# A change to a kernel

A Trainium2 kernel in raw Bass. Each change is traced through the code before it is run; then its result is given, and at the end why.

## The inputs

From the reference program:

~~~python
kernel_name = 'mk_lm_tower_d1_tok_ids768_r4_e644d3'
~~~

The reference program's inputs, by name, type and shape:

~~~text
x: int32 [8, 512]
L0_tok_weight: float32 [8000, 192]
L0_attn_ln1_w: float32 [192]
L0_attn_ln1_b: float32 [192]
L0_attn_ln2_w: float32 [192]
L0_attn_ln2_b: float32 [192]
L0_attn_decay: float32 [192]
L0_attn_first: float32 [192]
L0_attn_Wk_a: float32 [192, 192]
L0_attn_Wv_a: float32 [192, 192]
L0_attn_Wr_a: float32 [192, 192]
L0_attn_Wo_a: float32 [192, 192]
L0_attn_Wk_f: float32 [768, 192]
L0_attn_Wv_f: float32 [192, 768]
L0_attn_Wr_f: float32 [192, 192]
L0_ffn_in_weight: float32 [768, 192]
L0_ffn_in_bias: float32 [768]
L0_ffn_out_weight: float32 [768, 192]
~~~

## The kernel

This version passes the check below. Parts that the changes do not touch are left out, as marked.

~~~python
from contextlib import ExitStack
import concourse.bass as bass
from concourse import mybir
F32 = mybir.dt.float32
F32R = mybir.dt.float32r
I32 = mybir.dt.int32
U32 = mybir.dt.uint32
ALU = mybir.AluOpType
ACT = mybir.ActivationFunctionType
P = 128
EPS = 1e-5
M_START = -1e38
def tower(nc, x, table, ln1_w, ln1_b, ln2_w, ln2_b, decay, first, Wk, Wv, Wr, Wo, Wkf, Wvf, Wrf,
          w_in, b_in, w_out, out):
    B, T = x.shape
    VOCAB, C = table.shape
    HID = Wkf.shape[0]
    NT = T // P
    NH = HID // P
    CB = C - P
    PAIRS = B // 2
    assert T == 512 and P < C <= P + 64 and CB == 64 and HID % P == 0 and B % 2 == 0
    QKV = 5
    H0_SLOTS = 3
    steps = range(-2, PAIRS + 1)
    def has(p):
        return 0 <= p < PAIRS
    CHUNKS = {"qkv": QKV, "mix": NH + 2, "ffn": NH}
    norms = []
    for s in steps:
        for kind, p in (("qkv", s + 1), ("mix", s - 1), ("ffn", s - 1)):
# ... lines 32 to 42 left out
    token_outs = [("attn", 0, 0)]
    for p in range(PAIRS):
        token_outs += [("attn", p, 1), ("chan", p, 0), ("chan", p, 1), ("ffn", p, 0)]
        if has(p + 1):
            token_outs.append(("attn", p + 1, 0))
# ... lines 48 to 54 stand in the diff
        def sem(name):
            return ctx.enter_context(nc.semaphore(name))
        ident = sb("ident", [P, P])
        vec_rows = sb("vec_rows", [5 + NH, C])
        vec_cols = sb("vec_cols", [P, 2, 5])
        b_in_col = sb("b_in_col", [P, NH])
        wu = sb("wu", [P, 2, 2])
        bias_qkv = sb("bias_qkv", [P, QKV])
        bias_half = sb("bias_half", [P, QKV])
        bias_kf = sb("bias_kf", [P, NH])
        minus_half = sb("minus_half", [P, 2 * NT])
        qkv_w = sb("qkv_w", [P, 4, QKV * P], F32R)
        kf_w = sb("kf_w", [P, 4, HID], F32R)
        in_w = sb("in_w", [P, 4, HID], F32R)
        rf_w = sb("rf_w", [P, 4, C], F32R)
# ... lines 70 to 79 left out
        h0 = sb("h0", [P, H0_SLOTS, 2, NT, C])
        resid = sb("resid", [P, 2, NT, C])
# ... lines 82 to 104 left out
        def stage(m, c):
            at = taken[0]
            taken[0] += m * c
            return spare[:, at:at + m * c].rearrange("p (m c) -> p m c", c=c)
        nat_qkv = stage(QKV, C)
# ... lines 110 to 121 left out
        ps_t = ctx.enter_context(nc.psum_tensor("ps_t", [P, 2, T], F32))
        ps_c = ctx.enter_context(nc.psum_tensor("ps_c", [P, 4, T], F32))
# ... lines 124 to 127 left out
        lnb_in = sem("lnb_in")
        nat_qkv_in = sem("nat_qkv_in")
        nat_wo_in = sem("nat_wo_in")
        nat_rf_in = sem("nat_rf_in")
        nat_kf_in = sem("nat_kf_in")
# ... lines 133 to 138 stand in the diff
        h0_cleared = sem("h0_cleared")
        rows_ready = sem("rows_ready")
        edges_ready = sem("edges_ready")
        prep_filled = sem("prep_filled")
        prep_high = sem("prep_high")
        prep_low = sem("prep_low")
# ... lines 145 to 172 left out
        z_ready = sem("z_ready")
        act_step = sem("act_step")
# ... lines 175 to 177 left out
        prep = []
        for m in range(0, QKV, 2):
            prep.append(("split", qkv_w, nat_qkv, m, [P] * min(2, QKV - m), 0))
        prep.append(("wo", None, nat_wo, 0, [P, CB], None))
        prep.append(("rf", rf_w, nat_rf, 0, [P, CB], 1))
        for m in range(0, NH, 2):
            prep.append(("split", kf_w, nat_kf, m, [P, P], 1))
        for m in range(0, NH, 2):
            prep.append(("vf", None, nat_vf, m, [P, P], None))
        for m in range(0, NH, 2):
            prep.append(("split", in_w, nat_in, m, [P, P], None))
        SPLIT_W = {id(qkv_w): nat_qkv_in, id(kf_w): nat_kf_in, id(in_w): nat_in_in}
        PREPS = len(prep) + 2
        def prep_bank(n):
# ... lines 192 to 198 stand in the diff
            sp.dma_start(ids[:], x.rearrange("b (p j) -> p b j", j=NT)).then_inc(ids_in, 16)
            for n, v in enumerate((ln1_w, ln2_w, decay, first, ln2_b)):
                sp.dma_start(vec_rows[n:n + 1, :], v.rearrange("(a c) -> a c", a=1)).then_inc(vecs_in, 16)
            sp.dma_start(vec_rows[5:5 + NH, 0:P], b_in.rearrange("(a c) -> a c", c=P)).then_inc(vecs_in, 16)
            for m, w in enumerate((Wk, Wv, Wr)):
                sp.dma_start(nat_qkv[:, m, :], w[0:P, :]).then_inc(nat_qkv_in, 16)
            for m, half, w in ((3, 0, Wk), (3, 1, Wv), (4, 0, Wr), (4, 1, Wr)):
                sp.dma_start(nat_qkv[64 * half:64 * half + 64, m, :], w[P:C, :]).then_inc(nat_qkv_in, 16)
            sp.dma_start(ln1b_all, ln1_b.partition_broadcast(P)).then_inc(lnb_in, 16)
            sp.dma_start(ln2b_all, ln2_b.partition_broadcast(P)).then_inc(lnb_in, 16)
            for w, nat, s in ((Wo, nat_wo, nat_wo_in), (Wrf, nat_rf, nat_rf_in)):
                sp.dma_start(nat[:, 0, :], w[0:P, :]).then_inc(s, 16)
                sp.dma_start(nat[0:CB, 1, :], w[P:C, :]).then_inc(s, 16)
            sp.dma_start(nat_kf, Wkf.rearrange("(m p) c -> p m c", p=P)).then_inc(nat_kf_in, 16)
            sp.dma_start(nat_vf[:, 0, :], Wvf[0:P, :]).then_inc(nat_vf_in, 16)
# ... lines 214 to 219 stand in the diff
                    sp.dma_start(out[2 * p + q].rearrange("(p j) c -> p (j c)", j=NT),
                                 resid[:, q].rearrange("p j c -> p (j c)")).then_inc(out_stored[q], 16)
            for q in range(2):
                sp.wait_ge(out_stored[q], 16 * PAIRS)
        @block.gpsimd
        def _(pool):
# ... lines 226 to 231 left out
            def clear_rows(p):
                if p >= H0_SLOTS:
                    pool.wait_ge(res_ready, 2 * (p - H0_SLOTS) + 2)
                g.memset(h0[:, p % H0_SLOTS], 0.0).then_inc(h0_cleared, 1)
            def gather(p, q):
                b = 2 * p + q
                pool.wait_ge(h0_cleared, p + 1)
                if b == 0:
                    pool.wait_ge(rows_ready, 1)
                for j in range(NT):
                    g.indirect_dma_start(
                        out=h0[:, p % H0_SLOTS, q, j, :], out_offset=None, in_=table,
                        in_offset=bass.IndirectOffsetOnAxis(ap=rows[:, b * NT + j:b * NT + j + 1], axis=0),
                        bounds_check=VOCAB - 1, oob_is_err=False).then_inc(gathered[b], 16)
            def inv_sqrt(kind, p, q):
                e = norm_no[kind, p, q]
                k = 2 if kind == "qkv" else 1
                if e == 0:
                    pool.wait_ge(consts, 2)
                pool.wait_ge(var_ready, e + 1)
                g.tensor_tensor(rstd[:, e, 0:k, :].rearrange("p k j -> p (k j)"),
                                var_arg[:, e, 0:k, :].rearrange("p k j -> p (k j)"),
                                minus_half[:, 0:k * NT], ALU.pow).then_inc(rstd_ready, 1)
            def first_residual(p, q):
                e = norm_no["qkv", p, q]
# ... lines 257 to 259 left out
                for j in range(NT):
                    ins = g.tensor_scalar(resid[:, q, j, :], h0[:, p % H0_SLOTS, q, j, :],
                                          rstd[:, e, 0, j:j + 1], shift[:, e, 0, j:j + 1], ALU.mult, ALU.add)
                ins.then_inc(x0_ready, 1)
            def second_residual(p, q):
                pool.wait_ge(normed_ready, norm_no["mix", p, q] + 1)
                r = resid[:, q].rearrange("p j c -> p (j c)")
                g.tensor_tensor(r, r, h0[:, p % H0_SLOTS, q].rearrange("p j c -> p (j c)"),
                                ALU.add).then_inc(res_ready, 1)
            def weigh_values(p, j):
                t = tile_no(p, j)
                pool.wait_ge(e_ready, 2 * t + 2)
                if t:
                    pool.wait_ge(st_ready, 4 * t)
                v = val[:, p % 2, j, :].unsqueeze(1).to_broadcast([P, 2, T])
                g.tensor_tensor(ev[:], ex[:, 2:4, :], v, ALU.mult).then_inc(ev_ready, 1)
            def weigh_centre(p, j):
                t = tile_no(p, j)
                pool.wait_ge(w_ready, 2 * t + 2)
                g.tensor_tensor(cen[:, 0, :], cen[:, 1, :], val[:, p % 2, j, :],
                                ALU.mult).then_inc(ecv_ready, 1)
            def weigh_states(p, j, *parts):
                t = tile_no(p, j)
                for n in parts or (0, 1):
                    pool.wait_ge(st_ready, 4 * t + 2 * n + 2)
                    s = st[:, 2 * n:2 * n + 2, :]
                    g.tensor_tensor(s, s, wt[:, t % 2], ALU.mult).then_inc(sw_ready, 1)
            def square(p, q):
                n = chunk_start("mix", p, q)
                for m in range(0, NH, 2):
                    pool.wait_ge(c_freed, n + m + 1)
                    h = hid[:, q, m, :]
                    g.tensor_tensor(h, h, h, ALU.mult).then_inc(even_ready, 1)
            clear_rows(0)
            gather(0, 0)
# ... lines 295 to 325 stand in the diff
                    weigh_values(wkv, 1)
                if has(nxt) and nxt >= H0_SLOTS:
                    clear_rows(nxt)
                if has(mix):
                    inv_sqrt("ffn", mix, 0)
                if has(wkv):
                    weigh_centre(wkv, 1)
                    weigh_states(wkv, 1)
                if has(nxt) and nxt >= H0_SLOTS:
                    gather(nxt, 0)
                if has(mix):
                    inv_sqrt("ffn", mix, 1)
                if has(nxt):
                    if nxt >= H0_SLOTS:
                        gather(nxt, 1)
                    inv_sqrt("qkv", nxt, 0)
                    inv_sqrt("qkv", nxt, 1)
                if has(wkv):
                    first_residual(wkv, 0)
                    inv_sqrt("mix", wkv, 0)
        @block.scalar
        def _(act):
            a = nc.scalar
            own = [0]
            def after(ins):
                own[0] += 1
                ins.then_inc(act_step, 1)
                act.wait_ge(act_step, own[0])
            def prepare(first_item, last_item):
                for n, (kind, dst, nat, m, sizes, ln) in list(enumerate(prep))[first_item:last_item]:
                    bank = prep_bank(n)
# ... lines 357 to 359 left out
                    cols = sum(sizes)
                    if kind == "split" or kind == "rf":
                        if kind == "rf":
                            a.activation(nat_rf_t[:, 0, :], bank[:, 0:C], ACT.Identity).then_inc(act_step, 1)
                            a.activation(nat_rf_t[:, 1, :], bank[:, 256:256 + C], ACT.Identity).then_inc(act_step, 1)
                            own[0] += 2
                        at = m * P
                        sa = 1.0 if ln is None else vec_cols[:, 0, ln:ln + 1]
# ... lines 368 to 377 stand in the diff
                        own[0] += 1
                        act.wait_ge(edges_ready, 3)
                        a.activation(wo_b[0:64, 0, :], bank[64:128, 256:256 + C], ACT.Identity, scale=0.5)\
                            .then_inc(act_step, 1)
                        own[0] += 1
                        a.activation(wo_b[64:128, 1, :], bank[64:128, 256:256 + C], ACT.Identity, scale=0.5)\
                            .then_inc(prep_high, 1)
                    else:
                        a.activation(vf_w[:, m:m + 2, :], bank[:, 0:2 * C].rearrange("p (m c) -> p m c", c=C),
                                     ACT.Identity, scale=0.5).then_inc(prep_high, 1)
            def round_high(kind, p, q):
                e = norm_no[kind, p, q]
                act.wait_ge(t_filled, e + 1)
                if e >= 2:
                    act.wait_ge(c_filled, chunks_to[e - 2])
                a.activation(act_a[:, e % 2, 0, :], ps_t[:, 0], ACT.Identity).then_inc(high_ready, 1)
                a.activation(act_b[64:128, e % 2, :], ps_t[64:128, 1], ACT.Identity).then_inc(high_ready, 1)
# ... lines 395 to 401 stand in the diff
                    act.wait_ge(bias_ready, 1)
                a.activation(key[:, slot, q, :], bank[0], ACT.Identity, bias=bias_qkv[:, 0:1]).then_inc(c_freed, 1)
                act.wait_ge(c_filled, n + 2)
                a.activation(val[:, slot, q, :], bank[1], ACT.Identity, bias=bias_qkv[:, 1:2]).then_inc(c_freed, 1)
                act.wait_ge(c_filled, n + 3)
                a.activation(rec[:, slot, q, :], bank[2], ACT.Tanh, bias=bias_half[:, 2:3], scale=0.5)\
                    .then_inc(c_freed, 1)
                act.wait_ge(c_filled, n + 4)
                mine = slice(64 * q, 64 * q + 64)
                own[0] += 1
                a.activation(key[mine, slot, 2, :], bank[3][0:64], ACT.Identity, bias=bias_qkv[0:64, 3:4])\
                    .then_inc(act_step, 1)
                a.activation(val[mine, slot, 2, :], bank[3][64:128], ACT.Identity, bias=bias_qkv[64:128, 3:4])\
                    .then_inc(c_freed, 1)
                act.wait_ge(c_filled, n + 5)
                a.activation(rec[mine, slot, 2, :], bank[4][mine], ACT.Tanh, bias=bias_half[mine, 4:5], scale=0.5)\
                    .then_inc(c_freed, 1)
            def exp_steps(p, j):
                t, part = tile_no(p, j), j // 2
                act.wait_ge(d_ready, 2 * t + 1)
                a.activation(ex[:, 0:2, :], ex[:, 0:2, :], ACT.Exp, bias=wu[:, part, 0:1]).then_inc(e_ready, 1)
                act.wait_ge(d_ready, 2 * t + 2)
                a.activation(ex[:, 2:4, :], ex[:, 2:4, :], ACT.Exp).then_inc(e_ready, 1)
            def exp_weights(p, j):
                t, part = tile_no(p, j), j // 2
                act.wait_ge(w_arg, 2 * t + 1)
                a.activation(wt[:, t % 2], wt[:, t % 2], ACT.Exp).then_inc(w_ready, 1)
                act.wait_ge(w_arg, 2 * t + 2)
                a.activation(cen[:, 1, :], cen[:, 1, :], ACT.Exp, bias=wu[:, part, 1:2])\
                    .then_inc(w_ready, 1)
            def invert(p, j):
                t = tile_no(p, j)
                act.wait_ge(sum_ready, t + 1)
                d = wt[:, t % 2, 1, :]
                after(a.activation(d, d, ACT.Ln))
                a.activation(d, d, ACT.Exp, scale=-1.0).then_inc(rden_ready, 1)
# ... lines 438 to 445 left out
            def take_gate(p, q, h):
# ... lines 447 to 450 left out
                a.activation(gate[:, q, 2 * h:2 * h + 2, :].rearrange("p j c -> p (j c)"),
                             ps_c[:, (n + NH + h) % RING, 0:2 * C], ACT.Tanh, scale=0.5).then_inc(c_freed, 1)
            def take_ffn(p, q):
                n = chunk_start("ffn", p, q)
                act.wait_ge(o_filled, out_no["chan", p, q] + 2)
                for m in range(NH):
                    act.wait_ge(c_filled, n + m + 1)
                    a.activation(hid[:, q, m, :], ps_c[:, (n + m) % RING], ACT.Gelu, bias=b_in_col[:, m:m + 1])\
# ... lines 459 to 482 stand in the diff
                    own[0] += 1
                    a.activation(rf_bias_h[32:33, :].bitcast(F32R), bank[32:33, 0:C], ACT.Identity)\
                        .then_inc(prep_high, 1)
                if has(mix) and has(prj):
# ... lines 487 to 502 stand in the diff
                    exp_steps(wkv, 1)
                if has(mix):
# ... lines 505 to 511 stand in the diff
                    take_ffn(mix, 0)
                if has(wkv):
                    invert(wkv, 1)
                if has(mix):
                    round_high("ffn", mix, 1)
                    take_ffn(mix, 1)
                if has(nxt):
                    round_high("qkv", nxt, 0)
        @block.vector
        def _(dve):
            v = nc.vector
            own = [0]
            def step(ins):
                own[0] += 1
                ins.then_inc(dve_step, 1)
                return own[0]
            def after(ins):
                dve.wait_ge(dve_step, step(ins))
            def set_up():
# ... lines 531 to 537 left out
                bank = ps_c[:, 0]
                v.tensor_copy(vec_cols[:, 0, :], bank[:, 0:5]).then_inc(cols_ready, 1)
                v.tensor_copy(vec_cols[64:128, 1, :], bank[64:128, 16:21]).then_inc(cols_ready, 1)
                v.tensor_copy(vec_cols[0:64, 1, :], bank[64:128, 16:21]).then_inc(cols_ready, 1)
                v.tensor_copy(b_in_col[:], bank[:, 5:5 + NH]).then_inc(cols_ready, 1)
# ... lines 543 to 558 left out
            def prepare(first_item, last_item):
                for n, (kind, dst, nat, m, sizes, ln) in list(enumerate(prep))[first_item:last_item]:
                    bank = prep_bank(n)
                    if kind not in ("split", "rf"):
                        continue
                    dve.wait_ge(prep_high, n + 1)
                    cols, at = sum(sizes), m * P
                    sa = 1.0 if ln is None else vec_cols[:, 0, ln:ln + 1]
# ... lines 567 to 574 stand in the diff
                        if half:
                            step(ins)
                    ins.then_inc(prep_low, 1)
            def statistics(kind, p, q, src):
                e = norm_no[kind, p, q]
# ... lines 580 to 586 left out
                if kind == "qkv":
                    step(v.tensor_scalar(var_arg[:, e, 1, :], var, 1.0 + EPS, EPS * EPS, ALU.mult, ALU.add))
                v.tensor_scalar(var_arg[:, e, 0, :], var, EPS, None, ALU.add).then_inc(var_ready, 1)
            def normalise(kind, p, q, src):
                e = norm_no[kind, p, q]
                k = 2 if kind == "qkv" else 1
# ... lines 593 to 599 left out
                for j in range(NT):
                    ins = v.tensor_scalar(normed[:, e % 2, j, :], src[:, j, :], rstd[:, e, k - 1, j:j + 1],
                                          shift[:, e, k - 1, j:j + 1], ALU.mult, ALU.add)
                    if j < NT - 1:
                        step(ins)
                ins.then_inc(normed_ready, 1)
            def embed_statistics(p, q):
                dve.wait_ge(gathered[2 * p + q], 16 * NT)
                statistics("qkv", p, q, h0[:, p % H0_SLOTS, q])
            def embed_normalise(p, q):
                normalise("qkv", p, q, h0[:, p % H0_SLOTS, q])
            def split_low(kind, p, q):
                e = norm_no[kind, p, q]
                dve.wait_ge(high_ready, 2 * e + 1)
                v.tensor_tensor(act_a[:, e % 2, 1, :], ps_t[:, 0], act_a[:, e % 2, 0, :].bitcast(F32),
                                ALU.subtract).then_inc(low_ready, 1)
                dve.wait_ge(high_ready, 2 * e + 2)
                v.tensor_tensor(act_b[0:64, e % 2, :], ps_t[64:128, 1], act_b[64:128, e % 2, :].bitcast(F32),
                                ALU.subtract).then_inc(low_ready, 1)
# ... lines 619 to 621 left out
            def maxima(p, j):
                t, part, k = tile_no(p, j), j // 2, key[:, p % 2, j, :]
                w = wu[:, part, 0:1].to_broadcast([P, T])
                dve.wait_ge(c_freed, chunk_end("qkv", p, 1 if j else 0))
                if t:
                    dve.wait_ge(w_arg, 2 * t - 1)
                step(v.tensor_tensor_scan(mx[:, 1:T + 1], w, k, M_START, ALU.add, ALU.max))
                done = step(v.tensor_tensor_scan(bass.AP(mx, 2 * T, [[2 * (T + 1), P], [-1, T]]),
                                                 w, bass.AP(key, ((p % 2) * 3 + j) * T + T - 1, [[6 * T, P], [-1, T]]),
                                                 M_START, ALU.add, ALU.max))
                dve.wait_ge(dve_step, done)
                v.tensor_tensor(ex[:, 0:2, :], mx_excl, mx_incl, ALU.subtract).then_inc(d_ready, 1)
                v.tensor_tensor(ex[:, 2:4, :], k.unsqueeze(1).to_broadcast([P, 2, T]), mx_incl, ALU.subtract)\
                    .then_inc(d_ready, 1)
            def common_max(p, j):
                t, part, k = tile_no(p, j), j // 2, key[:, p % 2, j, :]
                m = cen[:, 0, :]
                if t:
                    dve.wait_ge(sum_ready, t)
                if t >= 2:
                    dve.wait_ge(z_ready, t - 1)
                after(v.tensor_tensor(m, mx[:, 0:T], mx_b[:, 1:T + 1], ALU.max))
                after(v.scalar_tensor_tensor(m, k, wu[:, part, 1:2], m, ALU.add, ALU.max))
                v.tensor_tensor(wt[:, t % 2], mx_excl, m.unsqueeze(1).to_broadcast([P, 2, T]), ALU.subtract)\
                    .then_inc(w_arg, 1)
                v.tensor_tensor(cen[:, 1, :], k, m, ALU.subtract).then_inc(w_arg, 1)
            def back(tile, offset, count):
                return bass.AP(tile[:].tensor, offset, [[tile[:].ap[0][0], P], [-1, count]])
            def scans(p, j):
                t = tile_no(p, j)
                for n, (data, base) in enumerate(((ev, 0), (ex, 2 * T))):
                    if n == 0:
                        dve.wait_ge(ev_ready, t + 1)
                    src = ev[:, 0, :] if n == 0 else ex[:, 2, :]
                    v.tensor_tensor_scan(st[:, 2 * n, 1:T], ex[:, 0, 0:T - 1], src[:, 0:T - 1], 0.0,
                                         ALU.mult, ALU.add).then_inc(st_ready, 1)
                    v.tensor_tensor_scan(back(st, (2 * n + 1) * T + T - 2, T - 1),
                                         back(ex, T + T - 1, T - 1), back(data, base + T + T - 1, T - 1), 0.0,
                                         ALU.mult, ALU.add).then_inc(st_ready, 1)
            def sums(p, j):
                t = tile_no(p, j)
                dve.wait_ge(sw_ready, 2 * t + 2)
                dve.wait_ge(ecv_ready, t + 1)
                s = st[:].rearrange("p (n d) t -> p n d t", d=2)
                after(v.tensor_tensor(wt[:, t % 2], s[:, :, 0, :], s[:, :, 1, :], ALU.add))
                v.tensor_tensor(wt[:, t % 2], wt[:, t % 2], cen[:], ALU.add).then_inc(sum_ready, 1)
            def gated(p, j):
                t = tile_no(p, j)
                dve.wait_ge(rden_ready, t + 1)
                y, r = wt[:, t % 2, 0, :], rec[:, p % 2, j, :]
                after(v.tensor_tensor(y, y, wt[:, t % 2, 1, :], ALU.mult))
                if p:
                    dve.wait_ge(o_filled, out_no["attn", p - 1, min(j, 1)] + 2)
                v.scalar_tensor_tensor(mixed[:, j, :], r, 1.0, y, ALU.add, ALU.mult).then_inc(z_ready, 1)
            def add_attention(p, q):
                n = out_no["attn", p, q]
                dve.wait_ge(x0_ready, 2 * p + q + 1)
                for h in range(2):
                    dve.wait_ge(o_filled, n + h + 1)
                    r = resid[:, q, 2 * h:2 * h + 2, :].rearrange("p j c -> p (j c)")
                    v.tensor_tensor(r, ps_o[:, h, 0:2 * C], r, ALU.add).then_inc(o_freed, 1)
                dve.wait_ge(o_freed, n + 2)
                statistics("mix", p, q, resid[:, q])
            def square(p, q):
                n = chunk_start("mix", p, q)
                for m in range(1, NH, 2):
                    dve.wait_ge(c_freed, n + m + 1)
                    h = hid[:, q, m, :]
                    v.tensor_tensor(h, h, h, ALU.mult).then_inc(odd_ready, 1)
            def add_channel_mix(p, q):
# ... lines 692 to 699 left out
                r = resid[:, q].rearrange("p j c -> p (j c)")
                v.tensor_tensor(r, r, gate[:, q].rearrange("p j c -> p (j c)"), ALU.add).then_inc(h1_ready, 1)
                dve.wait_ge(h1_ready, 2 * p + q + 1)
                statistics("ffn", p, q, resid[:, q])
            def add_ffn(p, q):
                n = out_no["ffn", p, q]
                for h in range(2):
                    dve.wait_ge(o_filled, n + h + 1)
                    r = resid[:, q, 2 * h:2 * h + 2, :].rearrange("p j c -> p (j c)")
                    v.tensor_tensor(r, ps_o[:, h, 0:2 * C], r, ALU.add).then_inc(o_freed, 1)
            def fold_channel_biases():
                dve.wait_ge(nat_kf_in, 16)
                for m in range(NH):
                    fold_bias(bias_kf, nat_kf, ln2b_all, m)
                step(v.tensor_copy(ln2b_rep[:, 0, :], vec_cols[:, 0, 4:5].to_broadcast([P, P])))
                step(v.memset(ln2b_rep[0:64, 1, :], 0.0))
                v.tensor_copy(ln2b_rep[64:128, 1, :], vec_cols[64:128, 1, 4:5].to_broadcast([64, P]))\
                    .then_inc(bias_ready, 1)
            set_up()
            set_edges()
            embed_statistics(0, 0)
            prepare(0, 1)
            embed_normalise(0, 0)
            prepare(1, 3)
            embed_statistics(0, 1)
            split_low("qkv", 0, 0)
            dve.wait_ge(lnb_in, 32)
            dve.wait_ge(nat_qkv_in, 16 * 7)
            for m in range(QKV):
# ... lines 729 to 777 stand in the diff
                    scans(wkv, 1)
# ... lines 779 to 785 stand in the diff
                if has(wkv):
                    sums(wkv, 1)
                if has(mix):
                    normalise("ffn", mix, 1, resid[:, 1])
                if has(nxt):
                    embed_statistics(nxt, 0)
                    embed_statistics(nxt, 1)
                if has(mix):
                    split_low("ffn", mix, 1)
# ... lines 795 to 802 stand in the diff
                    add_ffn(mix, 0)
                if has(wkv):
                    add_attention(wkv, 0)
                if has(nxt):
                    split_low("qkv", nxt, 0)
# ... lines 808 to 810 left out
        def _(pe):
            mm = nc.tensor.matmul
            def turn(dst, src, rows_in):
                return nc.tensor.transpose(dst, src, ident[0:rows_in, 0:rows_in])
            def prepare(first_item, last_item):
                for n, (kind, dst, nat, m, sizes, ln) in list(enumerate(prep))[first_item:last_item]:
                    bank = prep_bank(n)
                    if kind == "split":
                        sem_in = SPLIT_W[id(dst)]
# ... lines 820 to 822 left out
                    if n >= 5:
                        pe.wait_ge(prep_high, n - 1)
                        pe.wait_ge(prep_low, splits(n - 1))
                    at = 0
                    if kind == "vf":
                        for i in range(2):
                            c = slice((m + i) * P, (m + i + 1) * P)
                            turn(bank[:, i * C:i * C + P], nat[:, 0, c], P)
                            ins = turn(bank[:, i * C + P:i * C + C], nat[0:CB, 1, c], CB)
                    else:
                        for i, size in enumerate(sizes):
                            turn(bank[:, at:at + size], nat[0:size, m + i, 0:P], size)
                            ins = turn(bank[:, 256 + at:256 + at + size], nat[0:size, m + i, C - P:C], size)
                            at += size
                    ins.then_inc(prep_filled, 1)
            def transposes(kind, p, q):
                e = norm_no[kind, p, q]
                pe.wait_ge(normed_ready, e + 1)
                if e:
                    pe.wait_ge(low_ready, 2 * e)
                for j in range(NT):
                    cols = slice(j, T, NT) if kind == "qkv" else slice(j * P, (j + 1) * P)
                    turn(ps_t[:, 0, cols], normed[:, e % 2, j, 0:P], P)
                    ins = turn(ps_t[:, 1, cols], normed[:, e % 2, j, C - P:C], P)
                ins.then_inc(t_filled, 1)
            def project(kind, p, q, w, chunks):
# ... lines 849 to 852 left out
                for m in range(chunks):
                    if n + m >= RING:
                        pe.wait_ge(c_freed, n + m + 1 - RING)
                    o, c = ps_c[:, (n + m) % RING], slice(m * P, (m + 1) * P)
# ... lines 857 to 861 left out
            def gate_rows(p, q, halves=(0, 1)):
                e = norm_no["mix", p, q]
                n = chunk_start("mix", p, q) + NH
                for h in halves:
                    pe.wait_ge(c_freed, n + h + 1 - RING)
                    for i in range(2):
                        tok = slice((2 * h + i) * P, (2 * h + i + 1) * P)
                        o = ps_c[:, (n + h) % RING, i * C:(i + 1) * C]
                        high, low, b = act_a[:, e % 2, 0, tok], act_a[:, e % 2, 1, tok], act_b[:, e % 2, tok]
                        mm(o, high, rf_w[:, 0, :], start=True, stop=False)
                        mm(o, high, rf_w[:, 1, :], start=False, stop=False)
                        mm(o, low, rf_w[:, 0, :], start=False, stop=False)
                        mm(o, b, rf_w[:, 2, :], start=False, stop=False)
                        mm(o, b, rf_w[:, 3, :], start=False, stop=False)
                        ins = mm(o, rf_pick[:], rf_bias[:], start=False, stop=True)
# ... lines 877 to 883 stand in the diff
                    for i in range(2):
                        o, tok = ps_o[:, h, i * C:(i + 1) * C], slice(2 * h + i, T, NT)
                        mm(o, mixed[:, q, tok], wo_a[:], start=True, stop=False)
                        ins = mm(o, mixed[:, 2, tok], wo_b[:, q, :], start=False, stop=True)
                    ins.then_inc(o_filled, 1)
            def hidden_out(kind, p, q, w, tiles, chunk_ready):
                n = out_no[kind, p, q]
                for j in tiles:
# ... lines 892 to 895 left out
                    for m in range(NH):
                        if j == 0:
                            pe.wait_ge(*chunk_ready(m))
                        ins = mm(o, hid[:, q, m, j * P:(j + 1) * P], w[:, m, :],
                                 start=(m == 0), stop=(m == NH - 1))
                    if i == 1:
                        ins.then_inc(o_filled, 1)
# ... lines 903 to 906 left out
                hidden_out("ffn", p, q, out_w, range(NT),
                           lambda m: (c_freed, chunk_start("ffn", p, q) + m + 1))
            pe.wait_ge(consts, 1)
            pe.wait_ge(vecs_in, 16 * 6)
            turn(ps_c[:, 0, 0:5 + NH], vec_rows[:, 0:P], 5 + NH)
# ... lines 912 to 938 stand in the diff
                    o = prep_bank(len(prep))[:, 0:C]
                    mm(o, ln2b_rep[:, 0, :], nat_rf_t[:, 0, :], start=True, stop=False)
                    mm(o, ln2b_rep[:, 1, :], nat_rf_t[:, 1, :], start=False, stop=True).then_inc(prep_filled, 1)
                    pe.wait_ge(prep_low, splits(len(prep)) + 1)
# ... lines 943 to 948 stand in the diff
                if has(mix) and not has(prj):
                    transposes("mix", mix, 1)
                if has(mix):
                    project("mix", mix, 1, kf_w, NH)
                    channel_out(mix, 0)
                    gate_rows(mix, 1)
# ... lines 955 to 960 stand in the diff
                    project("ffn", mix, 1, in_w, NH)
                if has(wkv):
                    attention_out(wkv, 0)
                if has(nxt):
                    transposes("qkv", nxt, 0)
# ... lines 966 to 987 left out
~~~

## The check

Each version is built for the chip and then run in the instruction-level simulator with its race detector on. The run must end, and the outputs must be finite and agree with the reference within bounds. A version can fail by a data race, a semaphore race, a deadlock, NaN or inf, wrong values, a read of memory that it has not written, or a refusal by the build. The simulator fills memory that was never written with NaN and refuses most reads of bytes that still belong to an earlier tile.

## Change 1, to the kernel above

~~~diff
--- before.py
+++ after.py
@@ -48,7 +48,7 @@
         token_outs.append(("ffn", p, 1))
     out_no = {key: 2 * n for n, key in enumerate(token_outs)}
     def tile_no(p, j):
-        return 3 * p + (j + 1) % 3
+        return 3 * p + (0, 2, 1)[j]
     with ExitStack() as ctx:
         def sb(name, shape, dt=F32):
             return ctx.enter_context(nc.sbuf_tensor(name, shape, dt))
@@ -133,6 +133,7 @@
         nat_in_in = sem("nat_in_in")
         nat_vf_in = sem("nat_vf_in")
         out_w_in = sem("out_w_in")
+        halves_in = sem("halves_in")
         gathered = [sem(f"gathered{b}") for b in range(B)]
         out_stored = [sem(f"out_stored{q}") for q in range(2)]
         consts = sem("consts")
@@ -192,7 +193,6 @@
             return ps_c[:, n + 1] if n < 3 else ps_o[:, (n - 3) % 2]
         def splits(k):
             return sum(item[0] in ("split", "rf") for item in prep[:k])
-        PREP_SLOTS = {-1: ((5, 7), (7, 9)), 0: ((9, 11), (11, len(prep)))}
         block = ctx.enter_context(nc.Block())
         @block.sync
         def _(sp):
@@ -214,6 +214,10 @@
             sp.dma_start(nat_vf[0:CB, 1, :], Wvf[P:C, :]).then_inc(nat_vf_in, 16)
             sp.dma_start(nat_in, w_in.rearrange("(m p) c -> p m c", p=P)).then_inc(nat_in_in, 16)
             sp.dma_start(out_w[:], w_out.rearrange("(m p) c -> p m c", p=P)).then_inc(out_w_in, 16)
+            for items, weights in ((8, (rf_w, kf_w)), (len(prep), (in_w,))):
+                sp.wait_ge(prep_low, splits(items))
+                for w in weights:
+                    sp.dma_start(w[0:64, 2:4, :].bitcast(F32), w[64:128, 2:4, :].bitcast(F32)).then_inc(halves_in, 16)
             for p in range(PAIRS):
                 for q in range(2):
                     sp.wait_ge(o_freed, out_no["ffn", p, q] + 2)
@@ -295,31 +299,41 @@
             gather(0, 1)
             inv_sqrt("qkv", 0, 0)
             inv_sqrt("qkv", 0, 1)
-            for s in steps[1:]:
+            clear_rows(1)
+            gather(1, 0)
+            weigh_values(0, 0)
+            weigh_centre(0, 0)
+            gather(1, 1)
+            weigh_states(0, 0)
+            weigh_values(0, 2)
+            inv_sqrt("qkv", 1, 0)
+            inv_sqrt("qkv", 1, 1)
+            weigh_centre(0, 2)
+            weigh_states(0, 2)
+            clear_rows(2)
+            gather(2, 0)
+            gather(2, 1)
+            for s in steps[2:]:
                 mix, wkv, nxt = s - 1, s, s + 2
-                if has(nxt) and nxt < H0_SLOTS:
-                    clear_rows(nxt)
-                    gather(nxt, 0)
-                    gather(nxt, 1)
                 if has(mix):
                     first_residual(mix, 1)
                     second_residual(mix, 0)
-                if has(wkv):
+                if has(wkv) and s > 0:
+                    weigh_values(wkv, 0)
+                if has(mix):
+                    inv_sqrt("mix", mix, 1)
+                if has(wkv) and s > 0:
+                    weigh_centre(wkv, 0)
+                    weigh_states(wkv, 0)
+                if has(mix):
+                    second_residual(mix, 1)
+                if has(wkv) and s > 0:
                     weigh_values(wkv, 2)
                 if has(mix):
-                    inv_sqrt("mix", mix, 1)
-                if has(wkv):
+                    square(mix, 0)
+                if has(wkv) and s > 0:
                     weigh_centre(wkv, 2)
                     weigh_states(wkv, 2)
-                if has(mix):
-                    second_residual(mix, 1)
-                if has(wkv):
-                    weigh_values(wkv, 0)
-                if has(mix):
-                    square(mix, 0)
-                if has(wkv):
-                    weigh_centre(wkv, 0)
-                    weigh_states(wkv, 0)
                 if has(mix):
                     square(mix, 1)
                 if has(wkv):
@@ -368,10 +382,12 @@
                         sb_ = 1.0 if ln is None else vec_cols[64:128, 1, ln:ln + 1]
                         a.activation(dst[:, 0, at:at + cols], bank[:, 0:cols], ACT.Identity, scale=sa)\
                             .then_inc(act_step, 1)
+                        own[0] += 1
+                        if n < 3:
+                            a.activation(dst[0:64, 2, at:at + cols], bank[64:128, 256:256 + cols],
+                                         ACT.Identity, scale=sb_).then_inc(act_step, 1)
+                            own[0] += 1
                         a.activation(dst[64:128, 2, at:at + cols], bank[64:128, 256:256 + cols],
-                                     ACT.Identity, scale=sb_).then_inc(act_step, 1)
-                        own[0] += 2
-                        a.activation(dst[0:64, 2, at:at + cols], bank[64:128, 256:256 + cols],
                                      ACT.Identity, scale=sb_).then_inc(prep_high, 1)
                     elif kind == "wo":
                         a.activation(wo_a[:], bank[:, 0:C], ACT.Identity, scale=0.5).then_inc(act_step, 1)
@@ -395,7 +411,7 @@
             def take_qkv(p, q):
                 n, slot = chunk_start("qkv", p, q), p % 2
                 if p >= 2:
-                    act.wait_ge(z_ready, tile_no(p - 2, q) + 1)
+                    act.wait_ge(z_ready, 3 * (p - 1))
                 bank = [ps_c[:, (n + i) % RING] for i in range(QKV)]
                 act.wait_ge(c_filled, n + 1)
                 if n == 0:
@@ -459,24 +475,34 @@
                         .then_inc(c_freed, 1)
             prepare(0, 5)
             round_high("qkv", 0, 0)
-            for s in steps[1:]:
+            take_qkv(0, 0)
+            exp_steps(0, 0)
+            round_high("qkv", 0, 1)
+            exp_weights(0, 0)
+            prepare(5, 7)
+            take_qkv(0, 1)
+            prepare(7, 9)
+            exp_steps(0, 2)
+            invert(0, 0)
+            exp_weights(0, 2)
+            round_high("qkv", 1, 0)
+            for s in steps[2:]:
                 mix, wkv, prj, nxt = s - 1, s, s + 1, s + 2
                 if has(prj):
                     round_high("qkv", prj, 1)
                     take_qkv(prj, 0)
-                if s in PREP_SLOTS:
-                    prepare(*PREP_SLOTS[s][0])
-                if has(wkv):
-                    exp_steps(wkv, 2)
+                if s == 0:
+                    prepare(9, 11)
+                if has(wkv) and s > 0:
+                    exp_steps(wkv, 0)
                 if has(mix):
                     round_high("mix", mix, 0)
                 if has(prj):
                     take_qkv(prj, 1)
-                if has(wkv):
-                    exp_weights(wkv, 2)
-                if s in PREP_SLOTS:
-                    prepare(*PREP_SLOTS[s][1])
+                if has(wkv) and s > 0:
+                    exp_weights(wkv, 0)
                 if s == 0:
+                    prepare(11, len(prep))
                     act.wait_ge(prep_filled, PREPS)
                     bank = prep_bank(len(prep))
                     a.activation(rf_bias[0:1, :], bank[0:1, 0:C], ACT.Identity).then_inc(act_step, 1)
@@ -487,16 +513,16 @@
                     round_high("mix", mix, 1)
                 if has(mix):
                     take_mix(mix, 0)
-                if has(wkv):
-                    exp_steps(wkv, 0)
+                if has(wkv) and s > 0:
+                    exp_steps(wkv, 2)
                 if has(mix):
                     take_gate(mix, 0, 0)
                     take_gate(mix, 0, 1)
                 if has(mix) and not has(prj):
                     round_high("mix", mix, 1)
-                if has(wkv):
-                    invert(wkv, 2)
-                    exp_weights(wkv, 0)
+                if has(wkv) and s > 0:
+                    invert(wkv, 0)
+                    exp_weights(wkv, 2)
                 if has(mix):
                     take_mix(mix, 1)
                 if has(wkv):
@@ -505,7 +531,7 @@
                     take_gate(mix, 1, 0)
                     take_gate(mix, 1, 1)
                 if has(wkv):
-                    invert(wkv, 0)
+                    invert(wkv, 2)
                     exp_weights(wkv, 1)
                 if has(mix):
                     round_high("ffn", mix, 0)
@@ -567,8 +593,9 @@
                     sb_ = 1.0 if ln is None else vec_cols[64:128, 1, ln:ln + 1]
                     step(v.scalar_tensor_tensor(dst[:, 1, at:at + cols], bank[:, 0:cols], sa,
                                                 dst[:, 0, at:at + cols].bitcast(F32), ALU.mult, ALU.subtract))
-                    for half in (1, 0):
-                        ins = v.scalar_tensor_tensor(dst[64 * half:64 * half + 64, 3, at:at + cols],
+                    for half in (1, 0) if n < 3 else (0,):
+                        rows_out = slice(0, 64) if half else slice(64, 128)
+                        ins = v.scalar_tensor_tensor(dst[rows_out, 3, at:at + cols],
                                                      bank[64:128, 256:256 + cols], sb_,
                                                      dst[64:128, 2, at:at + cols].bitcast(F32),
                                                      ALU.mult, ALU.subtract)
@@ -729,49 +756,60 @@
                 fold_bias(bias_qkv, nat_qkv, ln1b_all, m)
             v.tensor_scalar(bias_half[:], bias_qkv[:], 0.5, None, ALU.mult).then_inc(bias_ready, 1)
             embed_normalise(0, 1)
-            for s in steps[1:]:
+            maxima(0, 0)
+            split_low("qkv", 0, 1)
+            common_max(0, 0)
+            prepare(3, 7)
+            scans(0, 0)
+            maxima(0, 2)
+            prepare(7, 9)
+            sums(0, 0)
+            common_max(0, 2)
+            embed_statistics(1, 0)
+            embed_statistics(1, 1)
+            scans(0, 2)
+            embed_normalise(1, 0)
+            embed_normalise(1, 1)
+            gated(0, 0)
+            split_low("qkv", 1, 0)
+            fold_channel_biases()
+            for s in steps[2:]:
                 mix, wkv, prj, nxt = s - 1, s, s + 1, s + 2
                 if has(prj):
                     split_low("qkv", prj, 1)
-                if s == -1:
-                    prepare(3, 5)
-                if s in PREP_SLOTS:
-                    prepare(*PREP_SLOTS[s][0])
                 if has(mix):
                     normalise("mix", mix, 0, resid[:, 0])
-                if has(wkv):
+                if has(wkv) and s > 0:
+                    maxima(wkv, 0)
+                if has(mix):
+                    add_attention(mix, 1)
+                if has(wkv) and s > 0:
+                    common_max(wkv, 0)
+                if has(mix):
+                    split_low("mix", mix, 0)
+                    normalise("mix", mix, 1, resid[:, 1])
+                if has(wkv) and s > 0:
+                    scans(wkv, 0)
                     maxima(wkv, 2)
                 if has(mix):
-                    add_attention(mix, 1)
-                if has(wkv):
+                    split_low("mix", mix, 1)
+                if has(wkv) and s > 0:
+                    sums(wkv, 0)
                     common_max(wkv, 2)
-                if s in PREP_SLOTS:
-                    prepare(*PREP_SLOTS[s][1])
+                    scans(wkv, 2)
+                    gated(wkv, 0)
+                if has(mix):
+                    square(mix, 0)
+                if has(wkv):
+                    maxima(wkv, 1)
+                    sums(wkv, 2)
+                    common_max(wkv, 1)
                 if s == 0:
+                    prepare(9, len(prep))
                     dve.wait_ge(prep_high, len(prep) + 1)
                     v.tensor_tensor(rf_bias[32:33, :], prep_bank(len(prep))[32:33, 0:C],
                                     rf_bias_h[32:33, :], ALU.subtract).then_inc(prep_low, 1)
                 if has(mix):
-                    split_low("mix", mix, 0)
-                    normalise("mix", mix, 1, resid[:, 1])
-                if has(wkv):
-                    scans(wkv, 2)
-                    maxima(wkv, 0)
-                if has(mix):
-                    split_low("mix", mix, 1)
-                if has(wkv):
-                    sums(wkv, 2)
-                    common_max(wkv, 0)
-                    scans(wkv, 0)
-                if has(wkv):
-                    gated(wkv, 2)
-                if has(mix):
-                    square(mix, 0)
-                if has(wkv):
-                    maxima(wkv, 1)
-                    sums(wkv, 0)
-                    common_max(wkv, 1)
-                if has(mix):
                     square(mix, 1)
                     add_channel_mix(mix, 0)
                 if has(wkv):
@@ -779,7 +817,7 @@
                 if has(mix):
                     normalise("ffn", mix, 0, resid[:, 0])
                 if has(wkv):
-                    gated(wkv, 0)
+                    gated(wkv, 2)
                 if has(mix):
                     split_low("ffn", mix, 0)
                     add_channel_mix(mix, 1)
@@ -795,8 +833,6 @@
                 if has(nxt):
                     embed_normalise(nxt, 0)
                     embed_normalise(nxt, 1)
-                if s == -1:
-                    fold_channel_biases()
                 if has(wkv):
                     gated(wkv, 1)
                 if has(mix):
@@ -877,7 +913,7 @@
                     ins.then_inc(c_filled, 1)
             def attention_out(p, q):
                 n = out_no["attn", p, q]
-                pe.wait_ge(z_ready, tile_no(p, q) + 1)
+                pe.wait_ge(z_ready, tile_no(p, 1 if q else 2) + 1)
                 for h in range(2):
                     if n + h >= 2:
                         pe.wait_ge(o_freed, n + h - 1)
@@ -912,27 +948,31 @@
             turn(ps_c[:, 0, 16:21], vec_rows[0:5, C - P:C], 5).then_inc(prep_filled, 1)
             prepare(0, 5)
             transposes("qkv", 0, 0)
-            for s in steps[1:]:
+            pe.wait_ge(prep_low, splits(3))
+            project("qkv", 0, 0, qkv_w, QKV)
+            transposes("qkv", 0, 1)
+            prepare(5, 7)
+            project("qkv", 0, 1, qkv_w, QKV)
+            prepare(7, 9)
+            transposes("qkv", 1, 0)
+            for s in steps[2:]:
                 mix, wkv, prj, nxt = s - 1, s, s + 1, s + 2
                 if has(prj):
                     transposes("qkv", prj, 1)
                 if has(prj) and has(mix):
                     attention_out(mix, 1)
                 if has(prj):
-                    if prj == 0:
-                        pe.wait_ge(prep_low, splits(3))
                     project("qkv", prj, 0, qkv_w, QKV)
-                if s in PREP_SLOTS:
-                    prepare(*PREP_SLOTS[s][0])
+                if s == 0:
+                    prepare(9, 11)
                 if has(mix):
                     transposes("mix", mix, 0)
                 if has(mix) and not has(prj):
                     attention_out(mix, 1)
                 if has(prj):
                     project("qkv", prj, 1, qkv_w, QKV)
-                if s in PREP_SLOTS:
-                    prepare(*PREP_SLOTS[s][1])
                 if s == 0:
+                    prepare(11, len(prep))
                     pe.wait_ge(bias_ready, 2)
                     pe.wait_ge(prep_high, len(prep))
                     pe.wait_ge(prep_low, splits(len(prep) - 1))
@@ -943,6 +983,8 @@
                     pe.wait_ge(out_w_in, 16)
                 if has(mix) and has(prj):
                     transposes("mix", mix, 1)
+                if mix == 0:
+                    pe.wait_ge(halves_in, 16 * 2)
                 if has(mix):
                     project("mix", mix, 0, kf_w, NH)
                     gate_rows(mix, 0)
@@ -955,6 +997,9 @@
                     channel_out(mix, 1, range(NT - 1))
                     transposes("ffn", mix, 0)
                     channel_out(mix, 1, [NT - 1])
+                if mix == 0:
+                    pe.wait_ge(halves_in, 16 * 3)
+                if has(mix):
                     project("ffn", mix, 0, in_w, NH)
                     transposes("ffn", mix, 1)
                     ffn_out(mix, 0)
~~~

### Trace

1. The hunks, in order.
- `tile_no`: tile order within a pair becomes j = 0, 2, 1, used by every wait with `t`.
- New semaphore `halves_in`; `PREP_SLOTS` is removed.
- Sync queue: three SBUF-to-SBUF DMAs copy rows 64:128 to 0:64 of planes 2:4 of `rf_w`, `kf_w`, then `in_w`, each adding 16 to `halves_in`.
- GpSimd: step -1 and tiles (0,0), (0,2) are unrolled before a loop over `steps[2:]`; j=0 now precedes j=2.
- Scalar `prepare`: plane 2 rows 0:64 are written only for n < 3. `take_qkv` waits `z_ready` 3(p-1). Its loop is reordered.
- Vector `prepare`: plane 3 rows 0:64 only for n < 3. Its loop is unrolled and reordered; `fold_channel_biases()` moves.
- Tensor: `attention_out` wait changes, the prologue is unrolled, and two waits on `halves_in` (32 and 48) appear.

2. Does the tile order match its waits? j=0 is t=0, j=2 is t=1, j=1 is t=2. `attention_out(p, 0)` reads `mixed[:, 0]` and `mixed[:, 2]`, and waits for `tile_no(p, 2) + 1` = 3p+2, so both have been written. For q=1 it waits 3p+3. `take_qkv(2, 0)` waits for 3, that is, all of pair 0, and it runs on the scalar queue at s=1. `gated(0, 1)`, the third increment, is in the vector queue of s=0. The order is consistent.

3. Does the unrolled prologue stall? Scalar runs `take_qkv(0, 0)`, `exp_steps(0, 0)`, `round_high("qkv", 0, 1)`, `exp_weights(0, 0)`. Vector runs `maxima(0, 0)`, which feeds `exp_steps`, then `split_low("qkv", 0, 1)`, which needs the `round_high` that follows, then `common_max(0, 0)`, which feeds `exp_weights`. Each need is met by an earlier instruction of the other queue. `prepare(3, 7)` follows on vector and `prepare(5, 7)` on scalar and tensor. `maxima(0, 2)` needs `take_qkv(0, 1)`, which is after `prepare(5, 7)` on scalar and so needs nothing later. GpSimd's `inv_sqrt("qkv", 1, 0)` needs `embed_statistics(1, 0)`, which precedes `scans(0, 2)`; `weigh_states(0, 2)` comes after. No cycle is visible.

4. Are the tile buffers reused too soon? `maxima` at t=1 overwrites `mx` after `w_arg` 1 and `ex` after `scans(0, 0)`, which had waited `ev_ready`. `common_max` at t=1 overwrites `cen` after `sum_ready` 1, with `sums(0, 0)` printed ahead of it. At s=0 `common_max(0, 1)` has t=2 and waits `z_ready` 1; `gated(0, 0)` is in the prologue. At s=1, t=3, 4, 5 wait 2, 3 and 4; the fourth comes from `gated(wkv, 0)`, printed before `common_max(wkv, 1)`. These reuses are closed.

5. Does the steady loop stall around j=2? Vector `scans(wkv, 2)` needs GpSimd `weigh_values(wkv, 2)`, which needs scalar `exp_steps(wkv, 2)`, which follows `take_mix(mix, 0)`. That needs tensor `project("mix", mix, 0)`, behind `transposes("mix", mix, 1)`, whose normalise is earlier on vector. `gated(wkv, 0)` needs `invert(wkv, 0)`, after the two `take_gate` calls, which need `gate_rows(mix, 0)`. It moves forward.

6. Who writes rows 0:64 of planes 2 and 3? For qkv, n is 0..2 and both halves are still written by engines. For rf (n=4), kf and in, engines write only 64:128 and the DMAs fill the rest. The old prep slots ended at 9 and 11, and the new sync wait at item 8 fits `kf_w` items 5, 6, 7, so NH = 6, vf is 8..10, in is 11..13, and `len(prep)` is 14. `splits(8)` = 3+1+3 = 7 and `splits(14)` = 10. Vector increments `prep_low` once per split item as the last instruction, after `prep_high`, so the sources are complete when the DMAs read them. The `bitcast(F32)` makes source and destination float32, so no cast is needed on the sync queue.

7. Does sync's wait block the output stores or the prologue? `prep_low` 10 is reached in vector's `prepare(9, len(prep))` at s=0, which depends on no output store. The wait ends.

8. What do the two waits on `halves_in` prove? The sync lines are, in sequence:
`sp.wait_ge(prep_low, splits(8))`, DMA of `rf_w`, DMA of `kf_w`, `sp.wait_ge(prep_low, splits(len(prep)))`, DMA of `in_w`.
All three use `.then_inc(halves_in, 16)`. Nothing between the second and third waits for `halves_in` to reach 32; the only gate is `prep_low` 10. The reader is `pe.wait_ge(halves_in, 16 * 2)` at mix == 0, ahead of `project("mix", 0, 0, kf_w, NH)`.

9. Can something order the third DMA after that wait? The third is released by vector's prep items 11..13 at s=0. The tensor wait is at s=1. So the third DMA may be issued before the tensor engine reaches its wait, and the tensor engine does nothing that holds it back. Could the gap in time excuse it? The gate `prep_low` 10 is not a completion of the first two DMAs. The Trainium skill's DMA page says a DMA's 16 counts arrive from engines that finish independently (on the hardware queue, unused engines' share is added at once), and that with two DMAs in flight on one semaphore a wait may pass before the earlier has fully landed, because the later one fills the count. Here, for example, 16 from `rf_w`, 10 from `kf_w` and 6 from `in_w` make 32. Then `project` would read `kf_w[0:64, 2:4]` with six shares missing.

10. Is this a pattern that the rest of the file has? `vecs_in` 16*6, `nat_qkv_in` 16*7, `lnb_in` 32 are waited at their full totals, and `gathered` is one semaphore per batch row. The wait for 32 of 48 is a partial wait with a later increment unordered to it. The wait for 48 is sound, being the total.

11. Weighing: waits of the reordered tiles, buffers and queues close where their lines are printed. The fault that remains is the 32 wait on `halves_in`, which increments of the `in_w` copy can meet as well as those of `rf_w` and `kf_w`. It holds by structure, whatever the timing, so the detector should report it as a semaphore race; stale `kf_w` rows would be only the possible consequence. The forecast is a semaphore race.

Verdict before the run: it fails with a semaphore race (chance of passing: 10 in 100).

### Result

The version failed with a semaphore race.

~~~text
SemaphoreRace: PE (I-2778) waits for semaphore $110 halves_in >= 32, which can be met by SP (I-78) (incremented it to 16), SP (I-79) (incremented it to 32) and also by SP (I-79) (incremented it to 32), SP (I-81) (incremented it to 48): on hardware the wait may pass after either.
~~~

## Trying a fix

Steps 8 and 9 found this: SP (I-78) and SP (I-79), likely the `rf_w` and `kf_w` copies, make 32; SP (I-81), likely `in_w`, makes 48, unordered against PE (I-2778)'s wait. The third copy must follow the first two completions.

~~~diff
--- before.py
+++ after.py
@@ -217,4 +217,6 @@
             for items, weights in ((8, (rf_w, kf_w)), (len(prep), (in_w,))):
                 sp.wait_ge(prep_low, splits(items))
+                if items == len(prep):
+                    sp.wait_ge(halves_in, 16 * 2)
                 for w in weights:
                     sp.dma_start(w[0:64, 2:4, :].bitcast(F32), w[64:128, 2:4, :].bitcast(F32)).then_inc(halves_in, 16)
~~~

The `in_w` copy now starts only after `halves_in` has reached 32, when only the `rf_w` and `kf_w` copies can have counted, so its increments come after the counted ones. The wait for 48 remains a total. The new wait cannot stall: both copies are already issued, and nothing they need follows on the sync queue. The reordered loops remain the main risk, since the first message may have hidden a fault at a left-out line. Chance of passing: 82 in 100.

The patched version passed the check.

The pass confirms that the added wait removes the race; the patched version was not run on a chip. It cures the fault and keeps the copies and the new order. It gives up overlap between the `in_w` copy and the first two. "The third copy must follow the first two completions" is too strong: a semaphore of its own for the third copy would also leave no foreign increment to count. No other printed place needs mending.

## Why change 1 failed

The deciding rule, from the check's message: increments that a wait did not count, but with which it can also be met, must be ordered after the wait or after those it counted. The third copy had neither order. Its gate was already open: at `s == 0` the tensor queue had passed `pe.wait_ge(prep_low, splits(len(prep)) + 1)`. A chip could read rows 0:64 of `rf_w` or `kf_w` before they land (not run). Before the change the engines wrote those rows under `prep_high` and `prep_low`.

The trace in hindsight. Steps 8 and 9 decided it, and they hold. Step 9's sample of 16, 10 and 6 leaves `kf_w` short; the message's other meeting leaves the first copy, likely `rf_w`, short.

Step 6 inferred NH = 6 from the literals, and the finding does not need it. The patched version keeps the new tile order, the unrolled prologue and the copies themselves, so the doubts closed in steps 2 to 7 did not fail in the simulator.

To carry over. When a change adds several DMAs on one semaphore and a wait for less than their total, check that the later DMA cannot be issued until the earlier ones' full count has been waited for; a gate on another semaphore need not show that they have landed, and `prep_low` here does not: its own increment is not ordered after such a wait.
